# A change to a kernel

A Trainium2 kernel in Tile for eight cores. Each change is traced through the code before it is run; then its result is given, and at the end why.

## The inputs

From the reference program:

~~~python
kernel_name = 'mk_macaron_d1_jaxref_r8_b718cc'
~~~

The reference program's inputs, by name, type and shape, before any split over the cores:

~~~text
L0_attn_x: bfloat16 [8, 256, 128]
L0_attn_W_q: bfloat16 [128, 128]
L0_attn_W_k: bfloat16 [128, 128]
L0_attn_W_v: bfloat16 [128, 128]
L0_attn_W_o: bfloat16 [128, 128]
L0_ffn_gate_w: bfloat16 [8, 128]
L0_ffn_shared_gate: bfloat16 [256, 128]
L0_ffn_shared_up: bfloat16 [256, 128]
L0_ffn_shared_down: bfloat16 [128, 256]
L0_ffn_r_gate: bfloat16 [8, 256, 128]
L0_ffn_r_up: bfloat16 [8, 256, 128]
L0_ffn_r_down: bfloat16 [8, 128, 256]
~~~

## The kernel

This version passes the check below.

~~~python
import math
import numpy as np
import concourse.bass as bass
from concourse import mybir
from concourse.libnrt import ArmIdentity
from concourse.kernels.custom_comms.operand import get_peer_info
A = mybir.AluOpType
F = mybir.ActivationFunctionType
X = mybir.AxisListType.X
BF = mybir.dt.bfloat16
F16 = mybir.dt.float16
F32 = mybir.dt.float32
U32 = mybir.dt.uint32
H = 128
NE = 8
EPS = 1e-5
CAP = 64
NS = NE * CAP
SAFE = 70.0**2
GROUPS = [list(range(8))]
ET = mybir.EngineType
def input_shard_spec():
    return {"L0_attn_x": (("core_a", "core_b", "hbm"), None, None)}
def _tables():
    import ml_dtypes
    d = np.arange(H) % 8
    freq = np.exp(-math.log(10000.0) * (2.0 * (d // 2)) / 8.0)
    col = np.arange(256)
    pos = 2 * (col % 128) + col // 128
    ang = freq[:, None] * pos[None, :]
    c = np.cos(ang)
    s = np.sin(ang) * np.where(d % 2 == 0, -1.0, 1.0)[:, None]
    sc = 8.0**-0.25
    cs = np.stack([c * sc, c * sc, s * sc, s * sc], axis=1).reshape(H, 4 * 256)
    i = np.arange(H)
    jm = np.stack([i % 32 // 8 == j for j in range(4)], axis=1)
    slots = np.tile(CAP * np.arange(NE), (H, 2))
    experts = np.tile(np.arange(NE), (H, 1))
    id1 = np.concatenate([np.eye(H), jm, experts, slots], axis=1)
    swap = np.eye(H)[i ^ 1]
    block = i[:, None] // 8 == i[None, :] // 8
    before = i[:, None] < i[None, :]
    id2 = np.concatenate([before, block, swap], axis=1)
    return [t.astype(ml_dtypes.bfloat16) for t in (id1, id2, cs)]
class Ctx:
    pass
def kernel(tc, ins, outs):
    nc = tc.nc
    V, S, P, T = nc.vector, nc.scalar, nc.gpsimd, nc.tensor
    out = outs[0]
    id1_np, id2_np, cs_np = _tables()
    id1_d = nc.inline_tensor(id1_np, name="mk_const_id1")
    id2_d = nc.inline_tensor(id2_np, name="mk_const_id2")
    cb_d = nc.inline_tensor(cs_np, name="mk_const_cs")
    with (
        tc.sbuf_pool(name="w", bufs=1) as wp,
        tc.sbuf_pool(name="f1", bufs=1) as sp1,
        tc.sbuf_pool(name="at", bufs=1) as sp2,
        tc.sbuf_pool(name="f3", bufs=1) as sp3,
    ):
        pools = (sp1, sp2, sp3)
        k = Ctx()
        def wt(name, shape, dt=BF):
            return wp.tile(shape, dt, name=name)
        k.x = wt("x", [128, 2, H])
        id1 = wt("id1", [128, 156])
        id2 = wt("id2", [128, 384])
        cb = wt("cb", [128, 1024])
        cf = wt("cf", [128, 12], F32)
        gw = wt("gw", [8, H])
        sgn = wt("sgn", [128, 2, 128])
        sun = wt("sun", [128, 2, 128])
        sdn = wt("sdn", [128, 256])
        wn = wt("wn", [128, 4, 128])
        sgT = wt("sgT", [128, 1, 256])
        suT = wt("suT", [128, 1, 256])
        sdT = wt("sdT", [128, 2, 128])
        rgT = wt("rgT", [128, 1, 2048])
        ruT = wt("ruT", [128, 1, 2048])
        rdT = wt("rdT", [128, 2, 1024])
        wT = wt("wT", [128, 4, 128])
        xin = ins["L0_attn_x"][:, :, :].rearrange("b t h -> (b t) h")
        nc.sync.dma_start(out=k.x[:], in_=xin.rearrange("(p j) h -> p j h", j=2))
        def tr(t, ap, eng=nc.sync):
            eng.dma_start_transpose(out=t[:], in_=ap)
        nc.scalar.dma_start(out=id1[:], in_=id1_d[:, :])
        P.dma_start(out=gw[:], in_=ins["L0_ffn_gate_w"][:, :])
        nc.scalar.dma_start(out=sgn[:], in_=ins["L0_ffn_shared_gate"][:, :].rearrange("(p f) h -> p f h", f=2))
        nc.sync.dma_start(out=sun[:], in_=ins["L0_ffn_shared_up"][:, :].rearrange("(p f) h -> p f h", f=2))
        P.dma_start(out=id2[:], in_=id2_d[:, :])
        nc.sync.dma_start(out=sdn[:], in_=ins["L0_ffn_shared_down"][:, :])
        tr(ruT, ins["L0_ffn_r_up"][:, :, :].rearrange("e f h -> (e f) h"))
        tr(rgT, ins["L0_ffn_r_gate"][:, :, :].rearrange("e f h -> (e f) h"))
        tr(rdT, ins["L0_ffn_r_down"][:, :, :].rearrange("e h f -> (e h) f"))
        for i, w in enumerate("qkvo"):
            nc.sync.dma_start(out=wn[:, i], in_=ins["L0_attn_W_" + w][:, :])
        nc.sync.dma_start(out=cb[:], in_=cb_d[:, :])
        ident = id1[:, 0:128]
        slot0 = id1[:, 140:156]
        before = id2[:, 0:128]
        block = id2[:, 128:256]
        swap = id2[:, 256:384]
        ctab = cb[:, 0:512].rearrange("p (a t) -> p a t", a=2)
        stab = cb[:, 512:1024].rearrange("p (a t) -> p a t", a=2)
        jmask = cf[:, 0:4]
        experts = cf[:, 4:12]
        mh = wt("mh", [128, 2], F32)
        V.memset(mh[:], -0.5)
        mhalf = mh[:]
        wqT, wkT, wvT, woT = (wT[:, i] for i in range(4))
        every = wt("every", [128, 8, 256])
        junk = wt("junk", [128, 512])
        V.memset(junk[:], 0.0)
        preload = wt("preload", [128, 1], F32)
        S.activation(preload[:], junk[:, 0:1], F.Silu)
        ones = wt("ones", [128, 128])
        V.memset(ones[:], 1.0)
        vaug = wt("vaug", [128, 2, 16, 9])
        V.memset(vaug[:], 1.0)
        iota = wt("iota", [128, NS], F16)
        P.iota(iota[:], pattern=[[1, NS]], base=0, channel_multiplier=0, allow_small_or_imprecise_dtypes=True)
        gwT = wt("gwT", [128, 8])
        nsg = wt("nsg", [128, 8], F32)
        gwc = wt("gwc", [8, 128], F32)
        gws = wt("gws", [8, 1], F32)
        gwn = wt("gwn", [8, 2, 128])
        gwT2 = wt("gwT2", [128, 2, 8])
        wog = wt("wog", [128, 2, 8])
        wsw = wt("wsw", [128, 2, 128])
        m8b = wt("m8b", [128, 2, 8], F32)
        lgs = wt("lgs", [128, 2, 8], F32)
        ixb_ = wt("ixb_", [128, 2, 8], U32)
        def warm(dst, n, rhs=None):
            for _ in range(n):
                T.matmul(
                    dst, lhsT=junk[:, 0:128], rhs=junk[:] if rhs is None else rhs,
                    start=True, stop=True, skip_group_check=True,
                )
        def stats(sp, xt, n):
            st = sp.tile([128, 2, 6], F32, name=f"st{n}")
            mv = sp.tile([128, 2, 2], F32, name=f"mv{n}")
            rs = sp.tile([128, 2], F32, name=f"rs{n}")
            ve = sp.tile([128, 2], F32, name=f"ve{n}")
            for j in range(2):
                V.bn_stats(st[:, j], xt[:, j])
            for j in range(2):
                V.bn_aggr(mv[:, j], st[:, j])
            V.tensor_scalar(ve[:], mv[:, :, 1], EPS, None, A.add)
            P.tensor_tensor(rs[:], ve[:], mhalf, A.pow)
            return mv, rs
        def pick(lg, m8, ix):
            for j in range(2):
                V.max(m8[:, j], lg[:, j])
            for j in range(2):
                V.max_index(ix[:, j], m8[:, j], lg[:, j])
        def ffn(xt, n, out_dt, lgin=None):
            first = n == 1
            sp = pools[n - 1]
            with tc.psum_pool(name=f"fp{n}", bufs=1, reuse_waits="tile") as pp:
                def ps(name, tag, shape, dt=F32):
                    bufs = {"misc": 1, "gu": 4}.get(tag, 1)
                    return pp.tile(shape, dt, name=f"{name}{n}", tag=tag, bufs=bufs)
                def sb(name, shape, dt=BF):
                    return sp.tile(shape, dt, name=f"{name}{n}")
                accf = ps("warm", "acc", [128, 512])[:]
                if first:
                    m8, ix = sb("m8", [128, 2, 8], F32), sb("ix", [128, 2, 8], U32)
                    warm(accf, 5)
                    px = ps("px", "gu", [128, 2, 128], BF)
                    xT = sb("xT", [128, 2, 128])
                    for j in range(2):
                        T.transpose(px[:, j], xt[:, j], ident)
                    S.copy(xT[:], px[:])
                    pg = ps("pg", "misc", [128, 8], BF)
                    T.transpose(pg[:], gw[:], ident[0:8, 0:8])
                    warm(accf, 1)
                else:
                    m8, ix = m8b, ixb_
                mv, rs = stats(sp, xt, n)
                y = sb("y", [128, 2, H])
                for j in range(2):
                    P.tensor_scalar(y[:, j], xt[:, j], mv[:, j, 0:1], rs[:, j : j + 1], A.subtract, A.mult)
                if not first:
                    pick(lgin, m8, ix)
                if first:
                    V.tensor_copy(cf[:], id1[:, 128:140])
                    V.tensor_copy(gwT[:], pg[:])
                    center_gate()
                    lg = ps("lg", "gu", [128, 3, 8])
                    for j in range(2):
                        T.matmul(lg[:, j], lhsT=xT[:, j], rhs=gwT[:], start=True, stop=True)
                    T.matmul(lg[:, 2], lhsT=ones[:], rhs=gwT[:], start=True, stop=True)
                    p1 = ps("p1", "gu", [128, 6, 128], BF)
                    for f in range(2):
                        T.transpose(p1[:, f], sgn[:, f], ident)
                        T.transpose(p1[:, 2 + f], sun[:, f], ident)
                        T.transpose(p1[:, 4 + f], sdn[:].rearrange("p (c f) -> p f c", f=2)[:, f], ident)
                    warm(accf, 1)
                    S.copy(sgT[:, 0], p1[:, 0:2].rearrange("p a b -> p (a b)"))
                    S.copy(suT[:, 0], p1[:, 2:4].rearrange("p a b -> p (a b)"))
                    S.copy(sdT[:], p1[:, 4:6])
                    L = sb("L", [128, 2, 8], F32)
                    V.tensor_scalar(nsg[:], lg[:, 2], -1.0, None, A.mult)
                    for j in range(2):
                        V.scalar_tensor_tensor(L[:, j], nsg[:], mv[:, j, 0:1], lg[:, j], A.mult, A.add)
                    pick(L, m8, ix)
                oh = sb("oh", [128, 2, 8])
                sel = sb("sel", [128, 2, 8], F32)
                slot = sb("slot", [128, 2], F32)
                flag = sb("flag", [1, 1], mybir.dt.int32)
                z = sb("z", [128, 2], F32)
                th = sb("th", [128, 2], F32)
                rss = sb("rss", [128, 2], F32)
                D = sb("D", [128, 2, NS])
                ys = sb("ys", [128, 2, H])
                V.tensor_tensor(
                    oh[:], experts[:, None, :].broadcast_to([128, 2, 8]), ix[:, :, 0:1].broadcast_to([128, 2, 8]), A.is_equal
                )
                pos = ps("pos", "misc", [128, 3, 8])
                ohf = oh[:].rearrange("p j e -> p (j e)")
                posf = pos[:, 0:2].rearrange("p j e -> p (j e)")
                T.matmul(posf, lhsT=ident, rhs=slot0, start=True, stop=False, skip_group_check=True)
                T.matmul(posf, lhsT=before, rhs=ohf, start=False, stop=False, skip_group_check=True)
                T.matmul(pos[:, 1], lhsT=ones[:], rhs=oh[:, 0], start=False, stop=True, skip_group_check=True)
                for j in range(2):
                    T.matmul(pos[:, 2], lhsT=ones[:], rhs=oh[:, j], start=False, stop=(j == 1), skip_group_check=True)
                V.tensor_tensor(z[:], m8[:, :, 0], rs[:], A.mult)
                S.activation(th[:], z[:], F.Tanh, scale=0.5)
                warm(accf, 2)
                V.tensor_tensor(sel[:], oh[:], pos[:, 0:2], A.mult)
                V.tensor_reduce(flag[:], pos[0:1, 2], X, A.max)
                V.tensor_reduce(slot[:], sel[:], X, A.add)
                V.scalar_tensor_tensor(rss[:], th[:], 1.0, rs[:], A.add, A.mult)
                keep = sb("keep", [128, 1], F32)
                P.memset(keep[:], 1.0)
                dT = ps("dT", "acc", [128, 2, 4, 128], BF)
                Dt = sb("Dt", [128, 2, 4, 128])
                nb = sb("nb", [128, 1], F32)
                def flip(j):
                    for r in range(4):
                        T.transpose(dT[:, j, r], D[:, j, r * 128 : r * 128 + 128], ident)
                V.tensor_scalar(D[:, 0], iota[:], slot[:, 0:1], None, A.is_equal)
                V.scalar_tensor_tensor(nb[:], mv[:, 1, 0:1], -1.0, rss[:, 1:2], A.mult, A.mult)
                V.tensor_scalar(D[:, 1], iota[:], slot[:, 1:2], None, A.is_equal)
                V.tensor_scalar(ys[:, 0], xt[:, 0], mv[:, 0, 0:1], rss[:, 0:1], A.subtract, A.mult)
                S.activation(ys[:, 1], xt[:, 1], F.Identity, bias=nb[:], scale=rss[:, 1:2])
                rv = nc.values_load(flag[:], min_val=0, max_val=256)
                with tc.If(rv > CAP):
                    routed_exact(sb, ps, xt, ix, ys, keep)
                for j in range(2):
                    flip(j)
                pT = ps("pT", "misc", [128, 2, 128], BF)
                yT = sb("yT", [128, 2, 128])
                V.tensor_scalar(
                    Dt[:].rearrange("p a b c -> p (a b c)"), dT[:].rearrange("p a b c -> p (a b c)"), keep[:], None, A.mult
                )
                yTf = yT[:].rearrange("p j t -> p (j t)")
                xe = sb("xe", [128, NS])
                hf = NS // 2
                for q in range(2):
                    pe = ps(f"pe{q}", ("gs", "us")[q], [128, hf])
                    c = slice(q * hf, q * hf + hf)
                    for j in range(2):
                        T.matmul(pe[:], lhsT=ys[:, j], rhs=D[:, j, c], start=(j == 0), stop=(j == 1))
                    S.activation(xe[:, c], pe[:], F.Copy, scale=0.5)
                for j in range(2):
                    T.transpose(pT[:, j], y[:, j], ident)
                V.tensor_copy(yT[:], pT[:])
                ss = sb("ss", [128, 2, 256])
                hs = sb("hs", [128, 2, 256])
                h = sb("h", [128, 2, 2, hf])
                sg = sb("sg", [128, 2, 2, hf])
                ob = sb("ob", [128, 4, 128])
                def expand(t, w, q, f):
                    for i in range(4):
                        e = q * 4 + i
                        c = e * 256 + f * 128
                        T.matmul(
                            t[:, i * CAP : i * CAP + CAP], lhsT=w[:, 0, c : c + 128], rhs=xe[:, e * CAP : e * CAP + CAP],
                            start=True, stop=True,
                        )
                gs = ps("gs", "gs", [128, 2, 256])
                us = ps("us", "us", [128, 2, 256])
                def shared(t, w):
                    for f in range(2):
                        T.matmul(t[:, f], lhsT=w[:, 0, f * 128 : f * 128 + 128], rhs=yTf, start=True, stop=True)
                for q in range(2):
                    for f in range(2):
                        tags = ("acc", "misc") if (q, f) == (1, 0) else ("gu", "gu")
                        g = ps("g", tags[0], [128, hf])
                        u = ps("u", tags[1], [128, hf])
                        expand(g, rgT, q, f)
                        S.activation(sg[:, q, f], g[:], F.Silu)
                        expand(u, ruT, q, f)
                        V.tensor_tensor(h[:, q, f], sg[:, q, f], u[:], A.mult)
                        if (q, f) == (0, 1):
                            shared(gs, sgT)
                        elif (q, f) == (1, 0):
                            shared(us, suT)
                S.activation(ss[:], gs[:], F.Silu)
                for j in range(2):
                    c = slice(j * 128, j * 128 + 128)
                    V.tensor_tensor(hs[:, :, c], ss[:, :, c], us[:, :, c], A.mult)
                acc = [ps("acc0", "acc", [128, 128]), ps("acc1", "gs", [128, 128])]
                o = [ps(f"o{q}", "gu", [128, 2, 128]) for q in range(2)]
                def down(t, q, f):
                    for i in range(4):
                        e = q * 4 + i
                        b = (e % 2) * CAP
                        T.matmul(
                            t[b : b + CAP, i // 2], lhsT=h[:, q, f, i * CAP : i * CAP + CAP],
                            rhs=rdT[:, f, e * 128 : e * 128 + 128], start=(f == 0 and i < 2), stop=(f == 1),
                            tile_position=(0, b), skip_group_check=True,
                        )
                def scatter(j, q):
                    for r in range(2 * q, 2 * q + 2):
                        T.matmul(acc[j][:], lhsT=Dt[:, j, r], rhs=ob[:, r], start=(r == 0), stop=(r == 3))
                for q in range(2):
                    for f in range(2):
                        down(o[q], q, f)
                    S.copy(ob[:, 2 * q : 2 * q + 2], o[q][:])
                for j in range(2):
                    scatter(j, 0)
                for j in range(2):
                    for fs in range(2):
                        T.matmul(acc[j][:], lhsT=hs[:, fs, j * 128 : j * 128 + 128], rhs=sdT[:, fs], start=False, stop=False)
                for j in range(2):
                    scatter(j, 1)
                if first:
                    prep_late(ps)
                xo = wt(f"xo{n}", [128, 2, H], out_dt)
                for j in range(2):
                    V.scalar_tensor_tensor(xo[:, j], acc[j][:], 0.5, xt[:, j], A.mult, A.add)
            return xo
        def routed_exact(sb, ps, xt, ix, ys, keep):
            idf = sb("idf", [128, 2], F32)
            dg = sb("dg", [128, 2, 128])
            ixs = sb("ixs", [128, 256])
            yst = sb("yst", [128, 256])
            M = sb("M", [128, 256])
            xm = sb("xm", [128, 256])
            sg = sb("sgx", [128, 256])
            h = sb("hx", [128, 2, 256])
            V.memset(keep[:], 0.0)
            V.tensor_copy(idf[:], ix[:, :, 0])
            pt = ps("xt", "misc", [128, 2, 128], BF)
            pi = ps("xi", "gu", [128, 2, 128])
            gu = ps("xg", "gu", [128, 2, 256])
            for j in range(2):
                V.tensor_scalar(dg[:, j], ident, idf[:, j : j + 1], None, A.mult)
                T.transpose(pt[:, j], ys[:, j], ident)
                T.matmul(pi[:, j], lhsT=ones[:], rhs=dg[:, j], start=True, stop=True)
            V.tensor_scalar(yst[:], pt[:].rearrange("p j t -> p (j t)"), 0.5, None, A.mult)
            V.tensor_copy(ixs[:], pi[:].rearrange("p j t -> p (j t)"))
            with tc.For_i(0, NE) as e:
                V.tensor_scalar(M[:], ixs[:], experts[:, bass.ds(e, 1)], None, A.is_equal)
                V.tensor_tensor(xm[:], yst[:], M[:], A.mult)
                for f in range(2):
                    c = bass.ds(e * 256 + f * 128, 128)
                    T.matmul(gu[:, 0], lhsT=rgT[:, 0, c], rhs=xm[:], start=True, stop=True)
                    T.matmul(gu[:, 1], lhsT=ruT[:, 0, c], rhs=xm[:], start=True, stop=True)
                    S.activation(sg[:], gu[:, 0], F.Silu)
                    V.tensor_tensor(h[:, f], sg[:], gu[:, 1], A.mult)
                for j in range(2):
                    for f in range(2):
                        T.matmul(
                            pi[:, j], lhsT=h[:, f, j * 128 : j * 128 + 128], rhs=rdT[:, f, bass.ds(e * 128, 128)],
                            start=(f == 0), stop=(f == 1),
                        )
                    V.scalar_tensor_tensor(xt[:, j], pi[:, j], 0.5, xt[:, j], A.mult, A.add)
        late = {}
        def prep_late(ps):
            p2 = ps("p2", "gu", [128, 4, 128], BF)
            p3 = ps("p3", "gu", [128, 2, 128])
            pg = ps("pg2", "misc", [128, 2, 8], BF)
            for i in range(2):
                T.transpose(pg[:, i], gwn[:, i], ident[0:8, 0:8])
            S.copy(gwT2[:], pg[:])
            for i in range(4):
                T.transpose(p2[:, i], wn[:, i], ident)
            for i in range(2):
                T.matmul(p3[:, i], lhsT=wn[:, i], rhs=swap, start=True, stop=True)
            S.activation(preload[:], ones[:, 0:1], F.Exp)
            S.copy(wT[:], p2[:])
            S.copy(wsw[:], p3[:])
        def center_gate():
            V.tensor_reduce(gws[:], gw[:], X, A.add)
            P.tensor_scalar(gws[:], gws[:], 1.0 / H, None, A.mult)
            P.tensor_tensor(gwc[:], gw[:], gws[:].broadcast_to([8, 128]), A.subtract)
            P.tensor_copy(gwn[:, 0], gwc[:])
            P.tensor_tensor(gwn[:, 1], gwc[:], gwn[:, 0], A.subtract)
        def attn(xt):
            n = 2
            sp = pools[1]
            with tc.psum_pool(name="ap", bufs=1, reuse_waits="tile") as pp:
                def sb(name, shape, dt=BF):
                    return sp.tile(shape, dt, name=f"a_{name}")
                def ps(name, tag, shape, dt=F32):
                    return pp.tile(shape, dt, name=f"p_{name}", tag=tag, bufs={"s": 3, "m": 2}[tag])
                t1, t2, q, sq = (sb(nm, [128, 2, 256]) for nm in ("t1", "t2", "q", "sq"))
                km = sb("km", [128, 4, 256])
                E = sb("E", [128, 4, 4, 2, 256])
                a = sb("a", [128, 2, H])
                mv, rs = stats(sp, xt, n)
                P.memset(every[:], 0.0)
                junkp = ps("junk", "s", [128, 512])[:]
                pw = ps("wog", "m", [128, 8])
                for i in range(2):
                    T.matmul(pw[:], lhsT=wn[:, 3], rhs=gwT2[:, i], start=(i == 0), stop=(i == 1))
                warm(junkp, 6)
                xc = sb("xc", [128, 2, H])
                dg = sb("dg", [128, 2, 128])
                yT = sb("yT", [128, 2, 128])
                for j in range(2):
                    V.tensor_scalar(xc[:, j], xt[:, j], mv[:, j, 0:1], None, A.subtract)
                V.tensor_copy(wog[:, 0], pw[:])
                V.tensor_tensor(wog[:, 1], pw[:], wog[:, 0], A.subtract)
                for j in range(2):
                    V.tensor_scalar(dg[:, j], ident, rs[:, j : j + 1], None, A.mult)
                py = ps("yT", "m", [128, 2, 128])
                for j in range(2):
                    T.matmul(py[:, j], lhsT=xc[:, j], rhs=dg[:, j], start=True, stop=True)
                warm(junkp, 2)
                S.copy(yT[:], py[:])
                yTf = yT[:].rearrange("p j t -> p (j t)")
                for i, plain in ((1, wkT), (0, wqT)):
                    pb = ps(f"pb{i}", "s", [128, 256])
                    T.matmul(pb[:], lhsT=wsw[:, i], rhs=yTf, start=True, stop=True)
                    pa = ps(f"pa{i}", "s" if i else "m", [128, 256])
                    T.matmul(pa[:], lhsT=plain, rhs=yTf, start=True, stop=True)
                    V.tensor_tensor(t2[:, i], stab[:, i], pb[:], A.mult)
                    V.tensor_tensor(t1[:, i], ctab[:, i], pa[:], A.mult)
                    V.tensor_tensor(q[:, i], t1[:, i], t2[:, i], A.add)
                    if i:
                        S.activation(km[:, 0], q[:, 1], F.Copy, scale=jmask[:, 0:1])
                pv = ps("pv", "m", [128, 2, 128])
                for j in range(2):
                    T.matmul(pv[:, j], lhsT=yT[:, j], rhs=wvT, start=True, stop=True)
                P.tensor_tensor(sq[:], q[:], q[:], A.mult)
                for j in range(1, 4):
                    V.tensor_scalar(km[:, j], q[:, 1], jmask[:, j : j + 1], None, A.mult)
                V.tensor_copy(vaug[:, :, :, 0:8], pv[:].rearrange("p j (h d) -> p j h d", d=8))
                nm2 = sb("nm2", [128, 2], F32)
                safe = sb("safe", [128, 1])
                o = ps("o", "m", [128, 2, 16, 9])
                begun = [True]
                def scores(j, gp):
                    st = ps("st", "s", [128, 2, 2, 256])
                    for i in range(2):
                        for gg in range(2):
                            r = 32 * (2 * gp + gg)
                            T.matmul(
                                st[:, gg, i], lhsT=km[r : r + 32, j, i * 128 : i * 128 + 128],
                                rhs=q[r : r + 32, 0], start=True, stop=True, tile_position=(r, 0),
                            )
                    if (j, gp) == (3, 1):
                        for gg in range(2):
                            S.activation(E[:, j, 2 * gp + gg], st[:, gg], F.Exp)
                    else:
                        S.activation(E[:, j, 2 * gp : 2 * gp + 2], st[:], F.Exp)
                def values(j, gp):
                    for gg in range(2):
                        g = 2 * gp + gg
                        for lt in range(2):
                            for i in range(2):
                                T.matmul(
                                    o[:, lt, 4 * g + j], lhsT=E[:, j, g, i, lt * 128 : lt * 128 + 128],
                                    rhs=vaug[:, i, 4 * g + j], start=begun[0], stop=(i == 1), skip_group_check=True,
                                )
                                begun[0] = False
                units = [(j, gp) for j in range(4) for gp in range(2)]
                for u in range(2):
                    scores(*units[u])
                hi = sb("xhi", [128, 2, 128])
                lo = sb("xlo", [128, 2, 128])
                xT = sb("xT", [128, 4, 128])
                flag = sb("flag", [1, 1], mybir.dt.int32)
                for u in range(8):
                    if u + 2 < 8:
                        scores(*units[u + 2])
                    if u == 0:
                        V.tensor_copy(hi[:], xt[:])
                        V.tensor_tensor(lo[:], xt[:], hi[:], A.subtract)
                    if u == 2:
                        n2 = ps("n2", "m", [128, 2, 256])
                        T.matmul(
                            n2[:].rearrange("p a t -> p (a t)"), lhsT=block, rhs=sq[:].rearrange("p a t -> p (a t)"),
                            start=True, stop=True,
                        )
                        V.tensor_reduce(nm2[:], n2[:], X, A.max)
                        V.tensor_scalar(safe[:], nm2[:, 0:1], nm2[:, 1:2], SAFE, A.mult, A.is_le)
                    if u == 4:
                        pf = ps("flag", "m", [1, 1])
                        T.matmul(pf[:], lhsT=safe[:], rhs=ones[:, 0:1], start=True, stop=True)
                        V.tensor_scalar(flag[:], pf[:], 128.0, None, A.subtract)
                    if u == 3:
                        px = ps("px", "m", [128, 4, 128], BF)
                        for j in range(2):
                            T.transpose(px[:, j], hi[:, j], ident)
                            T.transpose(px[:, 2 + j], lo[:, j], ident)
                        V.tensor_copy(xT[:], px[:])
                    values(*units[u])
                lg = ps("lg", "m", [128, 2, 8])
                lgf = [True]
                def lmm(j, lhsT, rhs, stop=False):
                    T.matmul(lg[:, j], lhsT=lhsT, rhs=rhs, start=lgf[0], stop=stop, skip_group_check=True)
                    lgf[0] = False
                for j in range(2):
                    lmm(j, xT[:, j], gwT2[:, 0])
                    lmm(j, xT[:, j], gwT2[:, 1])
                    lmm(j, xT[:, 2 + j], gwT2[:, 0])
                ri = sb("ri", [128, 2, 16], F32)
                V.reciprocal(ri[:], o[:, :, :, 8])
                V.tensor_tensor(
                    a[:].rearrange("p j (h d) -> p j h d", d=8), o[:, :, :, 0:8],
                    ri[:, :, :, None].broadcast_to([128, 2, 16, 8]), A.mult,
                )
                rv = nc.values_load(flag[:], min_val=-128, max_val=0)
                with tc.If(rv < 0):
                    exact(sb, ps, q, a)
                S.activation(preload[:], junk[:, 0:1], F.Silu)
                junkp = ps("warm", "s", [128, 2, 256])[:].rearrange("p a b -> p (a b)")
                pT = ps("aT", "s", [128, 2, 128], BF)
                aT = sb("aT", [128, 2, 128])
                for j in range(2):
                    T.transpose(pT[:, j], a[:, j], ident)
                warm(junkp, 1)
                V.tensor_copy(aT[:], pT[:])
                po = ps("wo", "s", [128, 2, 128])
                for j in range(2):
                    T.matmul(po[:, j], lhsT=aT[:, j], rhs=woT, start=True, stop=True)
                for j in range(2):
                    lmm(j, aT[:, j], wog[:, 0])
                    lmm(j, aT[:, j], wog[:, 1], True)
                warm(junkp, 4)
                xo = wt("x2", [128, 2, H], F32)
                V.tensor_tensor(xo[:], xt[:], po[:], A.add)
                S.copy(lgs[:], lg[:])
            return xo
        def exact(sb, ps, q, a):
            kh = sb("xkh", [128, 256])
            o = sb("xo", [128, 2, 16, 9], F32)
            nm = sb("xnm", [128, 1], F32)
            pr = sb("xpr", [128, 2, 128])
            prT = sb("xprT", [128, 2, 128])
            ri = sb("xri", [128, 2, 16], F32)
            with tc.For_i(0, 16) as hd:
                V.tensor_tensor(kh[:], q[:, 1], block[:, bass.ds(hd * 8, 1)].broadcast_to([128, 256]), A.mult)
                for lt in range(2):
                    st = ps("xst", "s", [128, 256])
                    T.matmul(st[:], lhsT=q[:, 0, lt * 128 : lt * 128 + 128], rhs=kh[:], start=True, stop=True)
                    V.tensor_reduce(nm[:], st[:], X, A.max, negate=True)
                    S.activation(pr[:], st[:].rearrange("p (i t) -> p i t", i=2), F.Exp, bias=nm[:])
                    pt = ps("xpt", "s", [128, 2, 128], BF)
                    for i in range(2):
                        T.transpose(pt[:, i], pr[:, i], ident)
                    V.tensor_copy(prT[:], pt[:])
                    po = ps("xpo", "s", [128, 9])
                    for i in range(2):
                        T.matmul(
                            po[:], lhsT=prT[:, i], rhs=vaug[:, i, bass.ds(hd, 1), :].rearrange("p a d -> p (a d)"),
                            start=(i == 0), stop=(i == 1),
                        )
                    V.tensor_copy(o[:, lt, bass.ds(hd, 1), :].rearrange("p a d -> p (a d)"), po[:])
            V.reciprocal(ri[:], o[:, :, :, 8])
            V.tensor_tensor(
                a[:].rearrange("p j (h d) -> p j h d", d=8), o[:, :, :, 0:8],
                ri[:, :, :, None].broadcast_to([128, 2, 16, 8]), A.mult,
            )
        with tc.manual_schedule(engines={ET.PE, ET.Activation, ET.DVE, ET.Pool}):
            x1 = ffn(k.x, 1, F32)
            x2 = attn(x1)
            x3 = ffn(x2, 3, BF, lgs)
            gate = P.nop()
        tc.hold_ready_signals(GROUPS, gate.ins)
        with tc.collective(replica_groups=GROUPS, shared_outs=[every[:]], sems=1) as cc:
            (recv,) = cc.sems
            place = {ArmIdentity(i, n=128).logical: ArmIdentity(i, n=128).pa for i in range(128)}
            for arm in tc.SwitchCoreId([ET.Pool], n=128):
                rank = arm.logical % 8
                routes = [get_peer_info(place[arm.logical - rank + r], place[arm.logical - rank]) for r in range(8)]
                cc.remote_dma(
                    every[:, rank], x3[:].rearrange("p j h -> p (j h)"), remote_sem=recv,
                    pid=routes[rank].peer_pid, routing_id=routes[rank].peer_routing_id,
                    dma_engine_mask=routes[rank].peer_dma_mask,
                )
                if rank == 0:
                    cc.wait_inc(recv, sum(bin(t.peer_dma_mask).count("1") for t in routes), acquire=[every[:]])
        nc.sync.dma_start(out=out[:, :, :].rearrange("r (p j) h -> p r (j h)", j=2), in_=every[:])
~~~

## The check

Each version is built for the chip and then run in the instruction-level simulator with its race detector on. The run must end, and the outputs must be finite and agree with the reference within bounds. A version can fail by a data race, a semaphore race, a deadlock, NaN or inf, wrong values, a read of memory that it has not written, or a refusal by the build. The simulator fills memory that was never written with NaN and refuses most reads of bytes that still belong to an earlier tile. Tile gives a tile its slot at its first write; tiles of one tag take their slots in the order in which the code first writes them, while other ready work may be reordered; a deadlock over slots is found when the kernel is built.

## Change 1, to the kernel above

~~~diff
--- before.py
+++ after.py
@@ -130,12 +130,9 @@
         m8b = wt("m8b", [128, 2, 8], F32)
         lgs = wt("lgs", [128, 2, 8], F32)
         ixb_ = wt("ixb_", [128, 2, 8], U32)
-        def warm(dst, n, rhs=None):
+        def warm(dst, n, cols=512):
             for _ in range(n):
-                T.matmul(
-                    dst, lhsT=junk[:, 0:128], rhs=junk[:] if rhs is None else rhs,
-                    start=True, stop=True, skip_group_check=True,
-                )
+                T.matmul(dst[:, 0:cols], lhsT=junk[:, 0:128], rhs=junk[:, 0:cols], start=True, stop=True, skip_group_check=True)
         def stats(sp, xt, n):
             st = sp.tile([128, 2, 6], F32, name=f"st{n}")
             mv = sp.tile([128, 2, 2], F32, name=f"mv{n}")
@@ -226,7 +223,7 @@
                     T.matmul(pos[:, 2], lhsT=ones[:], rhs=oh[:, j], start=False, stop=(j == 1), skip_group_check=True)
                 V.tensor_tensor(z[:], m8[:, :, 0], rs[:], A.mult)
                 S.activation(th[:], z[:], F.Tanh, scale=0.5)
-                warm(accf, 2)
+                warm(accf, 2 if first else 3)
                 V.tensor_tensor(sel[:], oh[:], pos[:, 0:2], A.mult)
                 V.tensor_reduce(flag[:], pos[0:1, 2], X, A.max)
                 V.tensor_reduce(slot[:], sel[:], X, A.add)
@@ -295,7 +292,7 @@
                         V.tensor_tensor(h[:, q, f], sg[:, q, f], u[:], A.mult)
                         if (q, f) == (0, 1):
                             shared(gs, sgT)
-                        elif (q, f) == (1, 0):
+                        elif (q, f) == (1, 1):
                             shared(us, suT)
                 S.activation(ss[:], gs[:], F.Silu)
                 for j in range(2):
@@ -423,16 +420,25 @@
                 warm(junkp, 2)
                 S.copy(yT[:], py[:])
                 yTf = yT[:].rearrange("p j t -> p (j t)")
+                pa, pb = [None] * 2, [None] * 2
                 for i, plain in ((1, wkT), (0, wqT)):
-                    pb = ps(f"pb{i}", "s", [128, 256])
-                    T.matmul(pb[:], lhsT=wsw[:, i], rhs=yTf, start=True, stop=True)
-                    pa = ps(f"pa{i}", "s" if i else "m", [128, 256])
-                    T.matmul(pa[:], lhsT=plain, rhs=yTf, start=True, stop=True)
-                    V.tensor_tensor(t2[:, i], stab[:, i], pb[:], A.mult)
-                    V.tensor_tensor(t1[:, i], ctab[:, i], pa[:], A.mult)
+                    pb[i] = ps(f"pb{i}", "s", [128, 256])
+                    T.matmul(pb[i][:], lhsT=wsw[:, i], rhs=yTf, start=True, stop=True)
+                    pa[i] = ps(f"pa{i}", "s" if i else "m", [128, 256])
+                    T.matmul(pa[i][:], lhsT=plain, rhs=yTf, start=True, stop=True)
+                def rope1(i):
+                    V.tensor_tensor(t1[:, i], ctab[:, i], pa[i][:], A.mult)
+                def rope2(i):
+                    V.tensor_tensor(t2[:, i], stab[:, i], pb[i][:], A.mult)
+                def rope(i):
                     V.tensor_tensor(q[:, i], t1[:, i], t2[:, i], A.add)
-                    if i:
-                        S.activation(km[:, 0], q[:, 1], F.Copy, scale=jmask[:, 0:1])
+                rope2(1)
+                rope1(1)
+                rope2(0)
+                rope(1)
+                S.activation(km[:, 0], q[:, 1], F.Copy, scale=jmask[:, 0:1])
+                rope1(0)
+                rope(0)
                 pv = ps("pv", "m", [128, 2, 128])
                 for j in range(2):
                     T.matmul(pv[:, j], lhsT=yT[:, j], rhs=wvT, start=True, stop=True)
@@ -509,6 +515,8 @@
                     lmm(j, xT[:, j], gwT2[:, 0])
                     lmm(j, xT[:, j], gwT2[:, 1])
                     lmm(j, xT[:, 2 + j], gwT2[:, 0])
+                junkp = ps("warm", "s", [128, 512])[:]
+                warm(junkp, 5, 256)
                 ri = sb("ri", [128, 2, 16], F32)
                 V.reciprocal(ri[:], o[:, :, :, 8])
                 V.tensor_tensor(
@@ -519,22 +527,25 @@
                 with tc.If(rv < 0):
                     exact(sb, ps, q, a)
                 S.activation(preload[:], junk[:, 0:1], F.Silu)
-                junkp = ps("warm", "s", [128, 2, 256])[:].rearrange("p a b -> p (a b)")
-                pT = ps("aT", "s", [128, 2, 128], BF)
+                po = [ps(f"wo{j}", "s", [128, 128]) for j in range(2)]
                 aT = sb("aT", [128, 2, 128])
                 for j in range(2):
-                    T.transpose(pT[:, j], a[:, j], ident)
+                    pT = ps(f"aT{j}", ("s", "m")[j], [128, 128], BF)
+                    T.transpose(pT[:], a[:, j], ident)
+                    if j:
+                        S.copy(aT[:, j], pT[:])
+                    else:
+                        V.tensor_copy(aT[:, j], pT[:])
                 warm(junkp, 1)
-                V.tensor_copy(aT[:], pT[:])
-                po = ps("wo", "s", [128, 2, 128])
-                for j in range(2):
-                    T.matmul(po[:, j], lhsT=aT[:, j], rhs=woT, start=True, stop=True)
+                for j in range(2):
+                    T.matmul(po[j][:], lhsT=aT[:, j], rhs=woT, start=True, stop=True)
                 for j in range(2):
                     lmm(j, aT[:, j], wog[:, 0])
                     lmm(j, aT[:, j], wog[:, 1], True)
-                warm(junkp, 4)
+                warm(junkp, 7)
                 xo = wt("x2", [128, 2, H], F32)
-                V.tensor_tensor(xo[:], xt[:], po[:], A.add)
+                for j in range(2):
+                    V.tensor_tensor(xo[:, j], xt[:, j], po[j][:], A.add)
                 S.copy(lgs[:], lg[:])
             return xo
         def exact(sb, ps, q, a):
~~~

### Trace

1. The diff, hunk by hunk.
 - `warm` takes `cols` instead of `rhs`, and writes `dst[:, 0:cols]` from `junk[:, 0:cols]`.
 - In `ffn`, `warm(accf, 2 if first else 3)` adds one filler matmul to tag "acc" in ffn 3.
 - `shared(us, suT)` moves from trip (1,0) to trip (1,1), touching tag "us".
 - The rope loop is split: four matmuls into `pb[1]`, `pa[1]`, `pb[0]` ("s") and `pa[0]` ("m"), then DVE work on `t1`, `t2`, `q`, and ACT on `km[:, 0]`.
 - `junkp` "warm" (tag "s") is now allocated and written before the `tc.If`, and stays in use after it.
 - `aT` becomes two transposes, one in "s" and one in "m", evacuated by DVE and ACT. `wo` becomes two "s" tiles, `xo` is written per half, and the last filler goes from 4 to 7.

2. `warm`. No remaining call passes `rhs`. Every destination is a [128, 512] fp32 AP: `accf`, `junkp` "junk" and `junkp` "warm". With cols=512 the slice is 2048 bytes, one bank, and with cols=256 it is 1024 bytes. The operand `junk` is [128, 512] bf16 and is zeroed by `V.memset(junk[:], 0.0)`. Widths of lhs and output agree: 128 columns of `junk`, 128 partitions. Legal.

3. Third filler in ffn 3. `accf` in that call is first written here, since the earlier fillers sit under `if first`. Tag "acc" has one slot, and the next tile is `dT`, whose first write (`flip`) comes after the fillers on the PE. The filler data is never read. `pos` is in tag "misc", another bank, so the filler's `start=True` cannot clear its bits.

4. Does moving `shared(us, suT)` leave a reader ahead of the writer, or hold a slot too long? Tag "us" held `pe1`, read into `xe` by ACT before any `expand`. `us` is then first written at trip (1,1), after `expand(u, ruT, 1, 1)`. Its only readers are the `hs` products, written after the loop. The DVE product for `h[:, 1, 1]` does not read `us`, so DVE reaches `hs` with no cycle. `gs` is still filled at (0,1). `acc1`, also tag "gs", is first written in `scatter(1, 0)` and waits only for `S.activation(ss[:], gs[:], ...)`. The trips' other tags are untouched: (1,0) still uses "acc" and "misc", and (1,1) uses two of the four "gu" slots. Closed.

5. Attn slot sizes. The largest "s" tile is `st` [128, 2, 2, 256] fp32, 4096 bytes or two banks, times three slots, giving six banks. The largest "m" tile is 2048 bytes, times two slots, giving two banks. The total of eight is unchanged, and every new tile is smaller than its tag's maximum.

6. Rope: can four matmuls issued ahead of the DVE reads run out of slots? "s" has three slots. `junk`'s last access is `warm(junkp, 2)`, earlier on the PE. `pb1` and `pa1` take the two free slots and `pb0` takes the slot `junk` gives back. None waits for DVE. `pa0` is in "m", where `wog` is released by the two DVE operations on `pw`, ahead of the `dg` work. So all four can be written before any rope read.
 - DVE then runs t2[1], t1[1], t2[0], q[1], t1[0], q[0]. Each add follows both of its products.
 - ACT's `km[:, 0]` reads `q[:, 1]`, after `rope(1)`.
 - `pv` takes the slot of `yT`, freed by `S.copy(yT[:], py[:])`. `o` takes `pa0`'s, freed by `rope1(0)`, which needs nothing from `pv`.
 - `stab` and `ctab` are SBUF while `pa` and `pb` are PSUM: one PSUM input per DVE instruction, as the Trainium skill's PSUM page demands.
 The first `scores` slots come from pb1, pa1 and pb0, whose readers all precede the last add. Values are the same arithmetic, reordered.

7. The early `junkp` "warm". Its first write follows all eight `st` tiles. They occupy three slots, released by the Exp activations. `values` on the PE already waits for those, so the fourth and later `st` tiles cycle as before and "warm" takes one freed slot. Its matmuls start and stop in their own bank; `lg` is open in an "m" bank. The page on PSUM makes `first_mm` clear only the output's own bank, so `lg`'s partial sum survives.

8. Can `exact` starve, with "warm" holding one of three "s" slots through the If? Inside, one trip of `lt` writes `xst`, `xpt`, `xpo`. With slots A and B: `xst` A, `xpt` B, `xpo` A. `xst` is released by the DVE max and the ACT Exp, both needed before the transposes into `xpt`. For lt=1: `xst` B after `prT` is copied, `xpt` A after the copy into `o`, `xpo` B. The 16 trips repeat this, at most two live at a time.
 Would a strict rotation ask for the held slot? In "m" the tile `o` is held while `n2`, `px`, `flag` and `lg` all use the other slot, so slots come from what is free. `lg` likewise already lives across the same If. Closed.

9. After the If. First writes in "s": `aT0`, `wo0`, `wo1`; the `tile()` calls for `po` come earlier, but a slot is given at the first write. Slots: warm, aT0, wo0 fill three, and `wo1` waits for `aT0`, released by `V.tensor_copy(aT[:, 0], pT[:])`. That copy needs only the first transpose, so no cycle appears.
 `aT1` is in "m", where `lg` holds one slot until `S.copy(lgs[:], lg[:])`, at the very end. Is the other free? `o` is last read by `V.reciprocal` and the product into `a`, before the If. The second transpose reads `a[:, 1]` and so follows that product in any case. `aT1` gets `o`'s slot.

10. New operands there. The transposes write bf16 from bf16 `a`, 128 contiguous columns, even length. The Trainium skill warns on transposes of odd count, which this is not. ACT reads bf16 PSUM and writes bf16 SBUF, legal. DVE writes `aT[:, 0]` and ACT writes `aT[:, 1]`, disjoint bytes. The `wo` and `lmm` matmuls read each half after its writer. Each `xo[:, j]` takes SBUF `xt` and PSUM `po[j]`, and both halves are written before ffn 3 reads them. The seven last fillers write "warm" only, and its reuse by `fp3` is ordered by Tile's release.

11. New names do not collide: p_wo0, p_wo1, p_aT0 and p_aT1 differ, and "a_aT" is SBUF. `po` inside `exact` is local.

12. Weighing. No unordered access, missing write or slot cycle was found, and the arithmetic is unchanged. The riskiest new access is "warm" held across `exact`; it closes because at most two of `xst`, `xpt`, `xpo` are live at once. Next is `aT1` in "m" beside `lg`, closed by the product into `a` having finished with `o`. The forecast is a pass.

Verdict before the run: it passes the check (chance of passing: 93 in 100).

### Result

The version deadlocked.

~~~text
concourse.bass_interp.DeadlockException: Deadlock detected!
Tile p_xst_716 (needed by I-696, BassTileConditionalBlock from kernel.py::527) is waiting for a slot of tag 's' of pool 'ap' (bufs=3); only 1 of that tag's slots is held (by p_warm_673), but this control-flow block can't start until as many are free as its body uses.
If the tiles on a line above must be live at the same time, raise bufs= for their tag or give some of them another tag.
Core 0, ins I-742, InstActivation from kernel.py::529 deadlocked waiting for instruction I-696, BassTileConditionalBlock from kernel.py::527 to start in instruction I-742
Core 0, ins I-747, InstMatmult from kernel.py::534 deadlocked waiting for instruction I-741, InstTensorTensor from kernel.py::577 to complete in instruction I-747
Core 0, ins I-747, InstMatmult from kernel.py::534 deadlocked waiting for instruction I-696, BassTileConditionalBlock from kernel.py::527 to start in instruction I-747
Core 0, ins I-747, InstMatmult from kernel.py::534 deadlocked waiting for instruction I-737, InstMatmult from kernel.py::571 to start in instruction I-747
Core 0, ins I-748, InstTensorCopy from kernel.py::538 deadlocked waiting for instruction I-747, InstMatmult from kernel.py::534 to complete in instruction I-748
Core 0, ins I-748, InstTensorCopy from kernel.py::538 deadlocked waiting for instruction I-696, BassTileConditionalBlock from kernel.py::527 to start in instruction I-748
Core 0, ins I-748, InstTensorCopy from kernel.py::538 deadlocked waiting for instruction I-737, InstMatmult from kernel.py::571 to start in instruction I-748
Core 0, ins I-750, InstMatmult from kernel.py::534 deadlocked waiting for instruction I-741, InstTensorTensor from kernel.py::577 to complete in instruction I-750
Core 0, ins I-750, InstMatmult from kernel.py::534 deadlocked waiting for instruction I-747, InstMatmult from kernel.py::534 to start in instruction I-750
Core 0, ins I-751, InstTensorCopy from kernel.py::536 deadlocked waiting for instruct
~~~

## Trying a fix

The build stops at line 527, `with tc.If(rv < 0)` (I-696). `p_xst_716` waits on tag "s": `p_warm_673` holds one of three slots, and the block cannot start until as many are free as its body uses. `exact` writes `xst`, `xpt` and `xpo`, so its need is likely all three. The change writes "warm" before the If and again after it (`warm(junkp, 1)`, `warm(junkp, 7)`). Those later matmuls wait for the block, and the block for the tile's release: a cycle. I-742 (529), I-747 and I-750 (534), I-748 (538) and I-751 (536) sit behind it; the message is cut at I-751. Step 8 counted only tiles live together. The repair here is to end "warm" before the If; a second tile for the later fillers keeps every filler, whereas a fourth two-bank "s" slot exceeds eight banks.

~~~diff
--- before.py
+++ after.py
@@ -528,4 +528,5 @@
                     exact(sb, ps, q, a)
                 S.activation(preload[:], junk[:, 0:1], F.Silu)
+                junkp = ps("warm2", "s", [128, 512])[:]
                 po = [ps(f"wo{j}", "s", [128, 128]) for j in range(2)]
                 aT = sb("aT", [128, 2, 128])
~~~

The first "warm" now ends with its five fillers, and the `st` tiles end with their Exp activations, so all three "s" slots are free for the block, as before the change. Afterwards `aT0`, `warm2` and `wo0` fill three slots, and `wo1` takes the slot that the DVE copy of `aT0` releases. The space stays at eight banks. `aT1` beside `lg` in "m" is the remaining new access, and `o` has been read by then. A hidden second fault seems unlikely. Chance of passing: 92 in 100.

The patched version passed the check.

The run confirms the split: with the first "warm" ended before `with tc.If(rv < 0):`, the block gets its "s" slots and the check passes, though the patched version was not run on a chip. The patch cures the fault. It keeps all the fillers and gives up only the shared tile. The pass covers the change's hunks together; none was tested alone, and no second place needs mending.

## Why change 1 failed

The rule is in the message: a control-flow block cannot start until as many slots of a tag are free as its body uses, as long as no tile that the body uses holds one of them already. Two "s" slots were free and it still waited, so the body needs all three; the message prints no such number. Before change 1 the "warm" tile was created and written after the If, so no "s" tile was in use on both sides of it.

On a chip. The build stops while the instructions are being ordered, so no program exists and nothing reaches a chip.

The trace in hindsight. Step 8 went wrong. It asked the right question, "Can `exact` starve, with "warm" holding one of three "s" slots through the If?", then closed it with "at most two live at a time". That handed slots out tile by tile inside the body and assumed, without checking, that the block may start with two free slots.

The printed code showed three "s" tiles per `lt` trip in `exact`, `"s": 3` in `ps`, and uses of `junkp` on both sides of the If.

That `lg` lives across the same If is true, but it proves nothing for "s": `lg` is in "m", and `exact` takes nothing from "m". Step 7 found a slot for "warm" but did not ask when it returns, and step 12 repeated step 8's argument. Step 9's slot order after the If was not reached by the failing run; the patched version passes with one more "s" tile there.

To carry over. When a tile that the body does not use is first written before a control-flow block such as `tc.If` and still used after it by instructions that wait for the block, subtract the slots of all such tiles from the tag's `bufs` and compare what is left with all the slots of that tag that the body uses, not with the number live at one moment. Do this per tag.
